# Attention block: completion semaphores of the stacked rope operands Q2, K2 and K3, kept per buffer parity

A Trainium2 kernel in raw Bass, reviewed for correctness before it was run.

## The reference

~~~python
import numpy as np
import jax
import jax.numpy as jnp
def _softmax(x, axis=-1):
    return jax.nn.softmax(x, axis=axis)
def _gelu(x):
    return jax.nn.gelu(x, approximate=True)
def _silu(x):
    return jax.nn.silu(x)
def _sigmoid(x):
    return jax.nn.sigmoid(x)
def _layernorm(x, axis=-1, eps=1e-05):
    m = jnp.mean(x, axis=axis, keepdims=True)
    v = jnp.var(x, axis=axis, keepdims=True)
    return (x - m) / jnp.sqrt(v + eps)
def _scatter_add(tgt, idx, src, axis=0):
    return tgt.at[idx].add(src)
def _segment_sum(src, seg, n):
    return jax.ops.segment_sum(src, seg, n)
kernel_name = 'mk_seq_postln_d2_jaxref_r8_47fc44'
def setup_inputs(seed: int=0):
    np.random.seed(seed)
    _w = jnp.asarray
    def _L0_attn_setup():
        import jax, jax.numpy as jnp
        import numpy as np
        import math
        H = 16
        DN = 128
        DR = 64
        DV = 128
        ROPE_BASE = 10000.0
        def _rope_cos_sin(seq_len, dim, dtype):
            inv_freq = 1.0 / ROPE_BASE ** (jnp.arange(0, dim, 2, dtype=jnp.float32) / dim)
            t = jnp.arange(seq_len, dtype=jnp.float32)
            freqs = t[:, None] * inv_freq[None, :]
            return (jnp.cos(freqs).astype(dtype), jnp.sin(freqs).astype(dtype))
        def _apply_rope(x, cos, sin):
            half = x.shape[-1] // 2
            x1, x2 = (x[..., :half], x[..., half:])
            c = cos[None, :, None, :]
            s = sin[None, :, None, :]
            return jnp.concatenate([x1 * c - x2 * s, x1 * s + x2 * c], axis=-1)
        key = jax.random.key(seed)
        ks = jax.random.split(key, 5)
        hidden = 256
        B, S = (1, 256)
        q_size = H * (DN + DR)
        v_size = H * DV
        std = 0.02
        return {'hidden_states': jax.random.normal(ks[0], (B, S, hidden), jnp.float32), 'Wq': jax.random.normal(ks[1], (q_size, hidden), jnp.float32) * std, 'Wk': jax.random.normal(ks[2], (q_size, hidden), jnp.float32) * std, 'Wv': jax.random.normal(ks[3], (v_size, hidden), jnp.float32) * std, 'Wo': jax.random.normal(ks[4], (hidden, v_size), jnp.float32) * std}
    _L0_attn_in = _L0_attn_setup()
    def _L0_ffn_setup():
        import jax, jax.numpy as jnp
        import numpy as np
        B, S, D, H = (4, 256, 256, 1024)
        def fwht(x):
            orig_shape = x.shape
            n = orig_shape[-1]
            x = x.reshape(-1, n)
            h = 1
            while h < n:
                xb = x.reshape(-1, n // (2 * h), 2, h)
                a = xb[:, :, 0, :]
                b = xb[:, :, 1, :]
                x = jnp.stack([a + b, a - b], axis=2).reshape(-1, n)
                h *= 2
            scale = jnp.asarray(1.0 / np.sqrt(n), dtype=x.dtype)
            return (x * scale).reshape(orig_shape)
        key = jax.random.key(seed)
        kx, k1, k2, k3 = jax.random.split(key, 4)
        x = jax.random.normal(kx, (B, S, D), dtype=jnp.float32)
        W1 = jax.random.normal(k1, (H, D), dtype=jnp.float32) * (1.0 / np.sqrt(D))
        W2 = jax.random.normal(k2, (D, H), dtype=jnp.float32) * (1.0 / np.sqrt(H))
        W3 = jax.random.normal(k3, (H, D), dtype=jnp.float32) * (1.0 / np.sqrt(D))
        return {'x': x, 'W1': W1, 'W2': W2, 'W3': W3}
    _L0_ffn_in = _L0_ffn_setup()
    def _L1_attn_setup():
        import jax, jax.numpy as jnp
        import numpy as np
        D = 256
        H = 8
        QK = D // 2
        FF = 1024
        CAP = 15.0
        EPS = 1e-06
        def _rmsnorm(x, w, eps=EPS):
            xf = x.astype(jnp.float32)
            var = jnp.mean(xf * xf, axis=-1, keepdims=True)
            return (w * xf * jax.lax.rsqrt(var + eps)).astype(x.dtype)
        def _soft_cap(x, cap=CAP):
            return cap * jnp.tanh(x / cap)
        def _mlstm_parallel(q, k, v, i_pre, f_pre):
            B, Hn, S, dqk = q.shape
            logfg = jax.nn.log_sigmoid(f_pre)
            Fcum = jnp.cumsum(logfg, axis=-1)
            Dmat = Fcum[..., :, None] - Fcum[..., None, :] + i_pre[..., None, :]
            causal = jnp.tril(jnp.ones((S, S), dtype=bool))
            Dmat = jnp.where(causal, Dmat, -jnp.inf)
            m = jnp.max(Dmat, axis=-1, keepdims=True)
            Smat = jnp.exp(Dmat - m)
            qk = jnp.einsum('bhsd,bhtd->bhst', q, k) / jnp.sqrt(jnp.float32(dqk))
            C = qk * Smat
            n = jnp.maximum(jnp.abs(jnp.sum(C, axis=-1, keepdims=True)), jnp.exp(-m))
            h = jnp.einsum('bhst,bhtd->bhsd', C / n, v)
            return h
        key = jax.random.key(seed)
        ks = jax.random.split(key, 17)
        sc = 0.02
        inp = {'x': jax.random.normal(ks[0], (2, 256, D), jnp.float32), 'norm1_w': jnp.ones((D,), jnp.float32), 'wq': jax.random.normal(ks[1], (D, QK), jnp.float32) * sc, 'wk': jax.random.normal(ks[2], (D, QK), jnp.float32) * sc, 'wv': jax.random.normal(ks[3], (D, D), jnp.float32) * sc, 'w_ig': jax.random.normal(ks[4], (D, H), jnp.float32) * sc, 'b_ig': jnp.zeros((H,), jnp.float32), 'w_fg': jax.random.normal(ks[5], (D, H), jnp.float32) * sc, 'b_fg': jnp.linspace(3.0, 6.0, H).astype(jnp.float32), 'w_og': jax.random.normal(ks[6], (D, D), jnp.float32) * sc, 'mh_w': jnp.ones((D,), jnp.float32), 'w_out': jax.random.normal(ks[7], (D, D), jnp.float32) * sc, 'norm2_w': jnp.ones((D,), jnp.float32), 'w_gate': jax.random.normal(ks[8], (D, FF), jnp.float32) * sc, 'w_up': jax.random.normal(ks[9], (D, FF), jnp.float32) * sc, 'w_down': jax.random.normal(ks[10], (FF, D), jnp.float32) * sc}
        return inp
    _L1_attn_in = _L1_attn_setup()
    def _L1_ffn_setup():
        import jax, jax.numpy as jnp
        import numpy as np
        HIDDEN = 256
        INTER = 1024
        B, S = (4, 128)
        def _qmatmul(x, w_int8, scale):
            y = jnp.einsum('bsh,ho->bso', x, w_int8.astype(x.dtype))
            return y * scale
        key = jax.random.key(seed)
        ks = jax.random.split(key, 7)
        x = jax.random.normal(ks[0], (B, S, HIDDEN), dtype=jnp.float32)
        w_gate = jax.random.randint(ks[1], (HIDDEN, INTER), -128, 128, dtype=jnp.int32).astype(jnp.int8)
        w_up = jax.random.randint(ks[2], (HIDDEN, INTER), -128, 128, dtype=jnp.int32).astype(jnp.int8)
        w_down = jax.random.randint(ks[3], (INTER, HIDDEN), -128, 128, dtype=jnp.int32).astype(jnp.int8)
        s_gate = jax.random.uniform(ks[4], (INTER,), dtype=jnp.float32) * 0.02 + 0.001
        s_up = jax.random.uniform(ks[5], (INTER,), dtype=jnp.float32) * 0.02 + 0.001
        s_down = jax.random.uniform(ks[6], (HIDDEN,), dtype=jnp.float32) * 0.02 + 0.001
        return {'x': x, 'w_gate': w_gate, 'w_up': w_up, 'w_down': w_down, 's_gate': s_gate, 's_up': s_up, 's_down': s_down}
    _L1_ffn_in = _L1_ffn_setup()
    _d = {'L0_attn_hidden_states': _L0_attn_in['hidden_states'], 'L0_attn_Wq': _L0_attn_in['Wq'], 'L0_attn_Wk': _L0_attn_in['Wk'], 'L0_attn_Wv': _L0_attn_in['Wv'], 'L0_attn_Wo': _L0_attn_in['Wo'], 'L0_ffn_W1': _L0_ffn_in['W1'], 'L0_ffn_W2': _L0_ffn_in['W2'], 'L0_ffn_W3': _L0_ffn_in['W3'], 'L1_attn_norm1_w': _L1_attn_in['norm1_w'], 'L1_attn_wq': _L1_attn_in['wq'], 'L1_attn_wk': _L1_attn_in['wk'], 'L1_attn_wv': _L1_attn_in['wv'], 'L1_attn_w_ig': _L1_attn_in['w_ig'], 'L1_attn_b_ig': _L1_attn_in['b_ig'], 'L1_attn_w_fg': _L1_attn_in['w_fg'], 'L1_attn_b_fg': _L1_attn_in['b_fg'], 'L1_attn_w_og': _L1_attn_in['w_og'], 'L1_attn_mh_w': _L1_attn_in['mh_w'], 'L1_attn_w_out': _L1_attn_in['w_out'], 'L1_attn_norm2_w': _L1_attn_in['norm2_w'], 'L1_attn_w_gate': _L1_attn_in['w_gate'], 'L1_attn_w_up': _L1_attn_in['w_up'], 'L1_attn_w_down': _L1_attn_in['w_down'], 'L1_ffn_w_gate': _L1_ffn_in['w_gate'], 'L1_ffn_w_up': _L1_ffn_in['w_up'], 'L1_ffn_w_down': _L1_ffn_in['w_down'], 'L1_ffn_s_gate': _L1_ffn_in['s_gate'], 'L1_ffn_s_up': _L1_ffn_in['s_up'], 'L1_ffn_s_down': _L1_ffn_in['s_down']}
    _x0 = _d['L0_attn_hidden_states']
    _d['L0_attn_hidden_states'] = jax.random.normal(jax.random.fold_in(jax.random.key(seed), 1), (4, 256, 256), dtype=_x0.dtype)
    del _x0
    return _d
def reference(L0_attn_hidden_states, L0_attn_Wq, L0_attn_Wk, L0_attn_Wv, L0_attn_Wo, L0_ffn_W1, L0_ffn_W2, L0_ffn_W3, L1_attn_norm1_w, L1_attn_wq, L1_attn_wk, L1_attn_wv, L1_attn_w_ig, L1_attn_b_ig, L1_attn_w_fg, L1_attn_b_fg, L1_attn_w_og, L1_attn_mh_w, L1_attn_w_out, L1_attn_norm2_w, L1_attn_w_gate, L1_attn_w_up, L1_attn_w_down, L1_ffn_w_gate, L1_ffn_w_up, L1_ffn_w_down, L1_ffn_s_gate, L1_ffn_s_up, L1_ffn_s_down):
    def _L0_attn_ref(hidden_states, Wq, Wk, Wv, Wo):
        import jax, jax.numpy as jnp
        import numpy as np
        import math
        H = 16
        DN = 128
        DR = 64
        DV = 128
        ROPE_BASE = 10000.0
        def _rope_cos_sin(seq_len, dim, dtype):
            inv_freq = 1.0 / ROPE_BASE ** (jnp.arange(0, dim, 2, dtype=jnp.float32) / dim)
            t = jnp.arange(seq_len, dtype=jnp.float32)
            freqs = t[:, None] * inv_freq[None, :]
            return (jnp.cos(freqs).astype(dtype), jnp.sin(freqs).astype(dtype))
        def _apply_rope(x, cos, sin):
            half = x.shape[-1] // 2
            x1, x2 = (x[..., :half], x[..., half:])
            c = cos[None, :, None, :]
            s = sin[None, :, None, :]
            return jnp.concatenate([x1 * c - x2 * s, x1 * s + x2 * c], axis=-1)
        B, S, _ = hidden_states.shape
        q = hidden_states @ Wq.T
        k = hidden_states @ Wk.T
        v = hidden_states @ Wv.T
        q_nope = q[:, :, :H * DN].reshape(B, S, H, DN)
        q_rope = q[:, :, H * DN:].reshape(B, S, H, DR)
        k_nope = k[:, :, :H * DN].reshape(B, S, H, DN)
        k_rope = k[:, :, H * DN:].reshape(B, S, H, DR)
        v = v.reshape(B, S, H, DV)
        cos, sin = _rope_cos_sin(S, DR, hidden_states.dtype)
        q_rope = _apply_rope(q_rope, cos, sin)
        k_rope = _apply_rope(k_rope, cos, sin)
        scores = jnp.einsum('bqhd,bkhd->bhqk', q_nope, k_nope) / math.sqrt(DN) + jnp.einsum('bqhd,bkhd->bhqk', q_rope, k_rope) / math.sqrt(DR)
        attn = jax.nn.softmax(scores, axis=-1)
        out = jnp.einsum('bhqk,bkhd->bqhd', attn, v)
        out = out.reshape(B, S, H * DV)
        return out @ Wo.T
    def _L0_ffn_ref(x, W1, W2, W3):
        import jax, jax.numpy as jnp
        import numpy as np
        B, S, D, H = (4, 256, 256, 1024)
        def fwht(x):
            orig_shape = x.shape
            n = orig_shape[-1]
            x = x.reshape(-1, n)
            h = 1
            while h < n:
                xb = x.reshape(-1, n // (2 * h), 2, h)
                a = xb[:, :, 0, :]
                b = xb[:, :, 1, :]
                x = jnp.stack([a + b, a - b], axis=2).reshape(-1, n)
                h *= 2
            scale = jnp.asarray(1.0 / np.sqrt(n), dtype=x.dtype)
            return (x * scale).reshape(orig_shape)
        up_gate = jnp.einsum('bsd,hd->bsh', x, W1)
        up_lin = jnp.einsum('bsd,hd->bsh', x, W3)
        hidden = jax.nn.silu(up_gate) * up_lin
        hidden = fwht(hidden)
        out = jnp.einsum('bsh,dh->bsd', hidden, W2)
        return out
    def _L1_attn_ref(x, norm1_w, wq, wk, wv, w_ig, b_ig, w_fg, b_fg, w_og, mh_w, w_out, norm2_w, w_gate, w_up, w_down):
        import jax, jax.numpy as jnp
        import numpy as np
        D = 256
        H = 8
        QK = D // 2
        FF = 1024
        CAP = 15.0
        EPS = 1e-06
        def _rmsnorm(x, w, eps=EPS):
            xf = x.astype(jnp.float32)
            var = jnp.mean(xf * xf, axis=-1, keepdims=True)
            return (w * xf * jax.lax.rsqrt(var + eps)).astype(x.dtype)
        def _soft_cap(x, cap=CAP):
            return cap * jnp.tanh(x / cap)
        def _mlstm_parallel(q, k, v, i_pre, f_pre):
            B, Hn, S, dqk = q.shape
            logfg = jax.nn.log_sigmoid(f_pre)
            Fcum = jnp.cumsum(logfg, axis=-1)
            Dmat = Fcum[..., :, None] - Fcum[..., None, :] + i_pre[..., None, :]
            causal = jnp.tril(jnp.ones((S, S), dtype=bool))
            Dmat = jnp.where(causal, Dmat, -jnp.inf)
            m = jnp.max(Dmat, axis=-1, keepdims=True)
            Smat = jnp.exp(Dmat - m)
            qk = jnp.einsum('bhsd,bhtd->bhst', q, k) / jnp.sqrt(jnp.float32(dqk))
            C = qk * Smat
            n = jnp.maximum(jnp.abs(jnp.sum(C, axis=-1, keepdims=True)), jnp.exp(-m))
            h = jnp.einsum('bhst,bhtd->bhsd', C / n, v)
            return h
        B, S, _ = x.shape
        dqk, dv = (QK // H, D // H)
        h_in = _rmsnorm(x, norm1_w)
        q = (h_in @ wq).reshape(B, S, H, dqk).transpose(0, 2, 1, 3)
        k = (h_in @ wk).reshape(B, S, H, dqk).transpose(0, 2, 1, 3)
        v = (h_in @ wv).reshape(B, S, H, dv).transpose(0, 2, 1, 3)
        o_pre = h_in @ w_og
        i_pre = _soft_cap(h_in @ w_ig + b_ig).transpose(0, 2, 1)
        f_pre = _soft_cap(h_in @ w_fg + b_fg).transpose(0, 2, 1)
        h = _mlstm_parallel(q, k, v, i_pre, f_pre)
        h = h.transpose(0, 2, 1, 3)
        hf = h.astype(jnp.float32)
        var = jnp.mean(hf * hf, axis=-1, keepdims=True)
        h_norm = hf * jax.lax.rsqrt(var + EPS) * mh_w.reshape(H, dv)
        h_norm = h_norm.reshape(B, S, D)
        h_out = jax.nn.sigmoid(o_pre) * h_norm
        x1 = x + h_out @ w_out
        h2 = _rmsnorm(x1, norm2_w)
        mlp = jax.nn.silu(h2 @ w_gate) * (h2 @ w_up) @ w_down
        return x1 + mlp
    def _L1_ffn_ref(x, w_gate, w_up, w_down, s_gate, s_up, s_down):
        import jax, jax.numpy as jnp
        import numpy as np
        HIDDEN = 256
        INTER = 1024
        B, S = (4, 128)
        def _qmatmul(x, w_int8, scale):
            y = jnp.einsum('bsh,ho->bso', x, w_int8.astype(x.dtype))
            return y * scale
        gate = jax.nn.silu(_qmatmul(x, w_gate, s_gate))
        up = _qmatmul(x, w_up, s_up)
        fuse = gate * up
        return _qmatmul(fuse, w_down, s_down)
    x = L0_attn_hidden_states
    x = _layernorm(x + _L0_attn_ref(x, L0_attn_Wq, L0_attn_Wk, L0_attn_Wv, L0_attn_Wo), axis=-1)
    x = _layernorm(x + _L0_ffn_ref(x, L0_ffn_W1, L0_ffn_W2, L0_ffn_W3), axis=-1)
    x = _layernorm(x + _L1_attn_ref(x, L1_attn_norm1_w, L1_attn_wq, L1_attn_wk, L1_attn_wv, L1_attn_w_ig, L1_attn_b_ig, L1_attn_w_fg, L1_attn_b_fg, L1_attn_w_og, L1_attn_mh_w, L1_attn_w_out, L1_attn_norm2_w, L1_attn_w_gate, L1_attn_w_up, L1_attn_w_down), axis=-1)
    x = _layernorm(x + _L1_ffn_ref(x, L1_ffn_w_gate, L1_ffn_w_up, L1_ffn_w_down, L1_ffn_s_gate, L1_ffn_s_up, L1_ffn_s_down), axis=-1)
    return x
_drawn_inputs = setup_inputs
def setup_inputs(seed=0):
    import zlib
    import numpy as np
    out = dict(_drawn_inputs(seed))
    spreads = {'L1_attn_norm1_w': (1.0, 0.2),
     'L1_attn_b_ig': (0.0, 0.8),
     'L1_attn_mh_w': (1.0, 0.6),
     'L1_attn_norm2_w': (1.0, 0.6)}
    factors = {'L0_attn_Wq': 8.0, 'L0_attn_Wk': 8.0, 'L1_attn_w_fg': 8.0, 'L1_attn_w_og': 3.001}
    for name, (base, spread) in spreads.items():
        noise = np.random.default_rng([zlib.crc32(name.encode()), seed]).standard_normal(out[name].shape)
        drawn = base * np.exp(spread * noise) if base else spread * noise
        out[name] = jnp.asarray(drawn.astype(out[name].dtype))
    for name, factor in factors.items():
        out[name] = (out[name] * factor).astype(out[name].dtype)
    return out
~~~

## The kernel before

This version failed with a semaphore race:

~~~text
SemaphoreRace: SP (I-105) increments semaphore 125:stack_q from 16 to 32 and is not ordered after PE (I-653)'s wait for it >= 16, which can be met by SP (I-84) (incremented it to 16) and also by this update: on hardware the wait may pass after either.
~~~

Parts that the change does not touch are left out, as marked.

~~~python
import math
import numpy as np
import concourse.bass as bass
from concourse import mybir
from contextlib import ExitStack
F32 = mybir.dt.float32
F32R = mybir.dt.float32r
I8 = mybir.dt.int8
ACT = mybir.ActivationFunctionType
ALU = mybir.AluOpType
AX = mybir.AxisListType
P = 128
B, S, D = 4, 256, 256
TOK = B * S
KT = D // P
TT = S // P
H, DN, DR, DV = 16, 128, 64, 128
HG = 4
NG = H // HG
SLOTS = NG * B
PIECE = 512
GP = 10
RING = 5
FF = 1024
FT = FF // P
SCALE = 1.0 / math.sqrt(DN)
LN_EPS = 1e-5
def attention(nc, keep, x_tok, x_T, w_att, w_ffn0, w2_raw, rope, ident_d, had_d):
    xTh, xTl, WBh, WBl, xres, ident = (keep[k] for k in ("xTh", "xTl", "WBh", "WBl", "xres", "ident"))
    QKh, QKl = keep["QKh"], keep["QKl"]
    rope_f = keep["stage"][:, 0:4 * PIECE].rearrange("p (a n) -> p a n", n=PIECE)
    with ExitStack() as ctx:
        def sb(name, shape, dt):
            return ctx.enter_context(nc.sbuf_tensor(name, shape, dt))
        def pb(name, shape, dt=F32):
            return ctx.enter_context(nc.psum_tensor(name, shape, dt))
        def sem(name):
            return ctx.enter_context(nc.semaphore(name))
        Vh = sb("Vh", [P, 2, TT, PIECE], F32R)
        Vl = sb("Vl", [P, 2, TT, PIECE], F32R)
        Q2 = sb("Q2", [P, 2, HG, S], F32R)
        K2 = sb("K2", [P, 2, HG, S], F32R)
        K3 = sb("K3", [P, 2, HG, S], F32R)
        rot_h = sb("rot_h", [P, 2, 2, S], F32R)
        rot_l = sb("rot_l", [P, 2, 2, S], F32R)
        OTh = sb("OTh", [P, 2, HG, S], F32R)
        OTl = sb("OTl", [P, 2, HG, S], F32R)
        PTh = sb("PTh", [P, 2, TT, S], F32R)
        PTl = sb("PTl", [P, 2, TT, S], F32R)
        raw = sb("raw", [P, RING, PIECE], F32)
        WOh, WOl = sb("WOh", [P, 2, PIECE], F32R), sb("WOl", [P, 2, PIECE], F32R)
        w2t = sb("w2t", [P, FT, D], F32)
        x_raw = w2t[:, :, :].rearrange("p (b t) n -> p b t n", b=B)
        had = keep["stage"][:, 4 * PIECE + D:4 * PIECE + D + P]
        stats = sb("stats0", [P, B - 1, TT, 6], F32)
        mv = sb("mv0", [P, B - 1, TT, 2], F32)
        vare = sb("vare0", [P, B - 1, TT], F32)
        rstd = sb("rstd0", [P, B - 1, TT], F32)
        mhalf = sb("mhalf0", [P, TT], F32)
        tables = sb("tables", [P, 2, 2, S], F32)
        probs = sb("probs", [P, 2, TT, S], F32)
        rmax = sb("rmax", [P, 2, TT], F32)
        nmax = sb("nmax", [P, 2, TT], F32)
        rsum = sb("rsum", [P, 2, TT], F32)
        rinv = sb("rinv", [P, 2, TT], F32)
        scr_q = nc.dram_tensor("scr_q", (2, 4, 32, HG, S), F32).ap()
        scr_k = nc.dram_tensor("scr_k", (2, 4, 32, HG, S), F32).ap()
        SC = [pb(f"SC{i}", [P, TT, S]) for i in range(2)]
        PT = pb("PT", [P, TT, S])
        O = pb("O", [P, 2 * S])
        PJ = [pb(f"PJ{i}", [P, 2 * S]) for i in range(3)]
        OUT = pb("OUT", [P, TT, D])
        BANK = [1, 2, 0, 1, 2, 0, 0, 1]
        x_in = [sem(f"x_in{b}") for b in range(B)]
        tab_in = sem("tab_in")
        res_in = sem("res_in")
        x_hi = sem("x_hi")
        x_split = sem("x_split")
        raw_in = [sem(f"raw_in{i}") for i in range(RING)]
        w_hi = sem("w_hi")
        w_split = sem("w_split")
        piece_ready = sem("piece_ready")
        rope_ready = sem("rope_ready")
        part_hi = sem("part_hi")
        part_split = sem("part_split")
        rope_prod = sem("rope_prod")
        rope_sum = sem("rope_sum")
        rope_hi = sem("rope_hi")
        rope_lo = sem("rope_lo")
        spill_q = sem("spill_q")
        spill_k = sem("spill_k")
        stack_q = sem("stack_q")
        stack_k = sem("stack_k")
        scores_ready = sem("scores_ready")
        rmax_ready = sem("rmax_ready")
        nmax_ready = sem("nmax_ready")
        exp_ready = sem("exp_ready")
        rinv_ready = sem("rinv_ready")
        probs_ready = sem("probs_ready")
        pT_ready = sem("pT_ready")
        pT_hi = sem("pT_hi")
        pT_split = sem("pT_split")
        head_ready = sem("head_ready")
        oT_hi = sem("oT_hi")
        oT_split = sem("oT_split")
        out_ready = sem("out_ready")
        acc_done = sem("acc_done")
        w2_in = sem("w2_in")
        tiles_done = sem("tiles_done")
        tail_ready = sem("tail_ready")
        tail_hi = sem("tail_hi")
        had_split = sem("had_split")
        xt_split = sem("xt_split")
        mh_set = sem("mh_set")
        ln_stats = sem("ln_stats")
        ln_aggr = sem("ln_aggr")
        ln_var = sem("ln_var")
        rstd_ready = sem("rstd_ready")
        x_new = sem("x_new")
        def weights(i, hi):
            return (WBh if hi else WBl)[:, i, :] if i < 8 else (WOh if hi else WOl)[:, i - 8, :]
        place, spare, butterflies = list(range(FT)), FT, []
        for step in (1, 2, 4):
            for i in range(FT):
                if not i & step:
                    a, b = place[i], place[i + step]
                    butterflies += [(spare, a, b, ALU.add), (b, a, b, ALU.subtract)]
                    place[i], spare = spare, a
        ORDER = [([2], [3]), ([4], [5]), ([], []), ([6], [7])]
        ROPE_STEP = 2
        EARLY_MAX = (0, 1, 2)
        ACC_STEP = 1
        TAIL = [(0, 1), (2,), (3, 4), (5,)]
        def w2_tile(i):
            return w2t[:, i, :] if i < FT else keep["stage"][:, 4 * PIECE:4 * PIECE + D]
        def w_down(hi, i):
            return (QKh if hi else QKl)[:, 0, i, :]
        def x_chunk(hi, c):
            return (xTh if hi else xTl)[:, :, c * S:(c + 1) * S]
        block = ctx.enter_context(nc.Block())
        @block.sync
        def _(sp):
            def spill(s, k, i):
                scr, spilled = ((scr_q, spill_q), (scr_k, spill_k))[i]
                for part, src, done in ((0, rot_h, rope_hi), (1, rot_l, rope_lo)):
                    sp.wait_ge(done, 2 * s + i + 1)
                    for half in range(2):
                        sp.dma_start(scr[k % 2, 2 * part + half].rearrange("p j n -> j p n"),
                                     src[:, i, half, :].bitcast(F32)).then_inc(spilled, 16)
            def fill(s, k):
                par = k % 2
                if k > 1:
                    sp.wait_ge(scores_ready, 4 * (s - 1))
                sp.wait_ge(spill_q, 64 * (s + 1))
                sp.dma_start(Q2[:, par, :, :].bitcast(F32),
                             scr_q[par].rearrange("r p j n -> (r p) j n")).then_inc(stack_q, 16)
                sp.wait_ge(spill_k, 64 * (s + 1))
                for dst, r in ((K2, 0), (K3, 2)):
                    for half in range(2):
                        sp.dma_start(dst[64 * half:64 * half + 64, par, :, :].bitcast(F32),
                                     scr_k[par, r:r + 2].rearrange("r p j n -> (r p) j n")).then_inc(stack_k, 16)
            def load_x(b):
                sp.dma_start(x_raw[:, b, :, :], x_T.rearrange("(t p) (b n) -> b p t n", p=P, b=B)[b]).then_inc(x_in[b], 16)
            def load_first(i):
                sp.dma_start(raw[:, i, :], w_att[0, :, i, :]).then_inc(raw_in[i], 16)
            load_x(0)
            load_first(0)
            load_first(1)
            sp.dma_start(tables[:, :, :, :], rope).then_inc(tab_in, 16)
            for i in range(2, RING):
                load_first(i)
            sp.dma_start(ident[:, :], ident_d).then_inc(tab_in, 16)
            load_x(1)
            for i in range(RING):
                sp.wait_ge(w_split, i + 1)
                sp.dma_start(raw[:, i, :], w_att[0, :, RING + i, :]).then_inc(raw_in[i], 16)
                if i == 1:
                    spill(0, 0, 0)
                if i == 3:
                    spill(0, 0, 1)
            fill(0, 0)
            load_x(2)
            load_x(3)
            spill(1, 1, 0)
            spill(1, 1, 1)
            fill(1, 1)
            sp.dma_start(had, had_d).then_inc(w2_in, 16)
            sp.dma_start(xres[:, :, :], x_tok.rearrange("(t p) d -> p t d", p=P)).then_inc(res_in, 16)
            def emit(s, k, g):
                last_group = k == 13 or k == 14
                pieces = FT if last_group else GP
                def load(i):
                    src = w_ffn0[:, i, :] if last_group else w_att[g + 1, :, i, :]
                    sp.dma_start(raw[:, i % RING, :], src).then_inc(raw_in[i % RING], 16)
                if k % 4 == 1:
                    for i in range(RING):
                        sp.wait_ge(w_split, GP * (g + 1) - RING + i + 1)
                        sp.wait_ge(raw_in[i], 32)
                        load(i)
                if k < 14:
                    spill(s + 2, k + 2, 0)
                    spill(s + 2, k + 2, 1)
                    fill(s + 2, k + 2)
                if k % 4 == 2:
                    for i in range(RING, pieces):
                        sp.wait_ge(w_split, GP * (g + 1) + i - RING + 1)
                        sp.wait_ge(raw_in[i % RING], 48)
                        load(i)
            sp.wait_ge(x_split, B)
            sp.dma_start(w2t[:, :, :].rearrange("p (a b) d -> p a (b d)", b=2), w2_raw).then_inc(w2_in, 16)
            for s in (0, 1):
                emit(s, s, 0)
            with sp.Fori(0, NG - 2) as g:
                for k in range(2, 6):
                    emit(4 * g + k, k, g + k // 4)
            for s in range(10, SLOTS):
                emit(s, s, s // 4)
        @block.tensor
        def _(pe):
            def three(out, lhs, rhs):
                n = len(lhs)
                for i, ((ah, al), (bh, bl)) in enumerate(zip(lhs, rhs)):
                    pe.matmul(out, ah, bh, start=(i == 0), stop=False)
                    pe.matmul(out, ah, bl, start=False, stop=False)
                    last = pe.matmul(out, al, bh, start=False, stop=(i == n - 1))
                return last
            def project(out, p, toks):
                for c in range(2):
                    w = slice((2 * (p % 2) + c) * P, (2 * (p % 2) + c + 1) * P)
                    at = 2 * (p // 2)
                    last = three(out[:, c * S:(c + 1) * S], [(WBh[:, at + t, w], WBl[:, at + t, w]) for t in range(KT)],
                                 [(xTh[:, t, toks], xTl[:, t, toks]) for t in range(KT)])
                return last
            def rope_piece(s, k, p):
                b = k % 4
                if p == 0:
                    pe.wait_ge(x_split, b + 1)
                    if b == 0:
                        pe.wait_ge(w_split, GP * (s // 4 if isinstance(s, int) else group[0]) + 2)
                if k == 1 and p == 0:
                    pe.wait_ge(part_split, 6)
                elif k:
                    pe.wait_ge(part_split, 6 * (s - 1) + 2 + p)
                project(PJ[BANK[p]], p, slice(b * S, b * S + S)).then_inc(rope_ready, 1)
            def bank_free(s, k, p):
                if p == 2 and k:
                    pe.wait_ge(part_split, 6 * s - 1)
                if p == 3:
                    if k < 2:
                        pe.wait_ge(rope_prod, 2 * s + 1)
                    else:
                        pe.wait_ge(part_split, 6 * s)
                if p == 4:
                    pe.wait_ge(rope_prod, 2 * s + 2)
                if p == 5:
                    pe.wait_ge(part_split, 6 * s + 1)
                if p == 6:
                    pe.wait_ge(part_split, 6 * s + 4)
                if p == 7:
                    if k in (0, 15):
                        pe.wait_ge(part_split, 6 * s + 2)
                    else:
                        pe.wait_ge(rope_prod, 2 * s + 3)
            def piece(s, k, p):
                b = k % 4
                out = PJ[BANK[p]]
                bank_free(s, k, p)
                if b == 0 and p % 2 == 0:
                    pe.wait_ge(w_split, GP * (s // 4 if isinstance(s, int) else group[0]) + 2 + p)
                if p < 6:
                    last = project(out, p, slice(b * S, b * S + S))
                else:
                    rows = slice(b * S + (p - 6) * P, b * S + (p - 5) * P)
                    last = three(out[:, :], [(xTh[:, t, rows], xTl[:, t, rows]) for t in range(KT)],
                                 [(WBh[:, 6 + t, :], WBl[:, 6 + t, :]) for t in range(KT)])
                last.then_inc(piece_ready, 1)
            def scores(s, k, j):
                u, par, bank = 4 * s + j, k % 2, SC[j % 2]
                if j == 0:
                    pe.wait_ge(stack_q, 16 * (s + 1))
                    pe.wait_ge(stack_k, 64 * (s + 1))
                pe.wait_ge(part_split, 6 * s + j + 1)
                if k > 0 or j >= 2:
                    pe.wait_ge(exp_ready, u - 1)
                for t in range(TT):
                    q, keys = slice(t * P, (t + 1) * P), slice(S, 2 * S)
                    out = bank[:, t, :]
                    pe.matmul(out, QKh[:, par, j, q], QKh[:, par, j, keys], start=True, stop=False)
                    pe.matmul(out, QKh[:, par, j, q], QKl[:, par, j, keys], start=False, stop=False)
                    pe.matmul(out, QKl[:, par, j, q], QKh[:, par, j, keys], start=False, stop=False)
                    pe.matmul(out, Q2[:, par, j, q], K2[:, par, j, :], start=False, stop=False)
                    last = pe.matmul(out, Q2[:, par, j, q], K3[:, par, j, :], start=False, stop=True)
                last.then_inc(scores_ready, 1)
            def turn_probs(u, j, first):
                pe.wait_ge(probs_ready, u + 1)
                if not first:
                    pe.wait_ge(pT_split, u)
                for t in range(TT):
                    for c in range(TT):
                        last = pe.transpose(PT[:, c, t * P:(t + 1) * P], probs[:, j % 2, t, c * P:(c + 1) * P],
                                            ident[:, :])
                last.then_inc(pT_ready, 1)
            def values(u, s, k, j, first):
                if j == 0:
                    pe.wait_ge(part_split, 6 * s + 6)
                pe.wait_ge(pT_split, u + 1)
                if not first:
                    pe.wait_ge(oT_split, u)
                heads = slice(j * DV, (j + 1) * DV)
                last = three(O[:, 0:S], [(Vh[:, k % 2, t, heads], Vl[:, k % 2, t, heads]) for t in range(TT)],
                             [(PTh[:, j % 2, t, :], PTl[:, j % 2, t, :]) for t in range(TT)])
                last.then_inc(head_ready, 1)
            def output(s, k, first):
                if k % 4 == 0:
                    pe.wait_ge(w_split, GP * ((s // 4 if isinstance(s, int) else group[0]) + 1))
                pe.wait_ge(oT_split, 4 * s + 4)
                if not first:
                    pe.wait_ge(acc_done, s)
                for t in range(TT):
                    rows = slice(t * P, (t + 1) * P)
                    last = three(OUT[:, t, :], [(OTh[:, k % 2, j, rows], OTl[:, k % 2, j, rows]) for j in range(HG)],
                                 [(WOh[:, j // 2, (j % 2) * D:(j % 2 + 1) * D],
                                   WOl[:, j // 2, (j % 2) * D:(j % 2 + 1) * D]) for j in range(HG)])
                last.then_inc(out_ready, 1)
            def tail(q):
                bank = PJ[q % 3]
                if q < 3:
                    pe.wait_ge(part_split, 6 * SLOTS)
                else:
                    pe.wait_ge(tail_hi, q - 2)
                if q < 4:
                    pe.wait_ge(w2_in, 32)
                    pe.wait_ge(tiles_done, len(butterflies))
                    for i in range(2):
                        last = pe.matmul(bank[:, i * D:(i + 1) * D], had, w2_tile(place[2 * q + i]),
                                         start=True, stop=True)
                else:
                    pe.wait_ge(x_new, q - 3)
                    for f in range(KT):
                        for t in range(TT):
                            last = pe.transpose(bank[:, f * S + t * P:f * S + (t + 1) * P],
                                                xres[:, TT * (q - 4) + t, f * P:(f + 1) * P], ident[:, :])
                last.then_inc(tail_ready, 1)
            def emit(s, k):
                for j in range(HG):
                    u = 4 * s + j
                    scores(s, k, j)
                    if j == ROPE_STEP and k < 14:
                        rope_piece(s + 2, k + 2, 0)
                    if k < 15:
                        for p in ORDER[j][0]:
                            piece(s + 1, k + 1, p)
                    if k > 0 or j >= 1:
                        turn_probs(u - 1, (j - 1) % 4, first=(k == 0 and j == 1))
                    if j == ROPE_STEP and k < 14:
                        rope_piece(s + 2, k + 2, 1)
                    if k < 15:
                        for p in ORDER[j][1]:
                            piece(s + 1, k + 1, p)
                    if j == 3 and k > 0:
                        output(s - 1, k - 1, first=(k == 1))
                    if k > 0 or j >= 2:
                        back = (s, k) if j >= 2 else (s - 1, k - 1)
                        values(u - 2, *back, (j - 2) % 4, first=(k == 0 and j == 2))
                    if k == 15:
                        for q in TAIL[j]:
                            tail(q)
            group = [0]
            for p in range(2):
                rope_piece(0, 0, p)
            for p in range(2, 8):
                piece(0, 0, p)
            for p in range(2):
                rope_piece(1, 1, p)
            for s in (0, 1):
                emit(s, s)
            with pe.Fori(0, NG - 1) as g:
                group[0] = g + 1
                for k in range(2, 6):
                    emit(4 * g + k, k)
            for s in (14, 15):
                emit(s, s)
            last_u = 4 * SLOTS - 1
            turn_probs(last_u, 3, False)
            values(last_u - 1, SLOTS - 1, 15, 2, False)
            values(last_u, SLOTS - 1, 15, 3, False)
            tail(6)
            output(SLOTS - 1, 15, False)
        def part_dst(k, p, hi):
            if p < 6:
                return (QKh if hi else QKl)[:, k % 2, p - 2, :]
            return (Vh if hi else Vl)[:, k % 2, p - 6, :]
        def plan(text):
            return [(word[0], int(word[1:])) for word in text.split()]
        START_ACT = plan("x0 w0 w1 w2 w3 p0 w4 p2 w5 p1 w6 p3 w7 p4 p5 p6 x1 p7 r0 r1 w8 w9 x2 x3")
        START_DVE = plan("x0 w0 w1 p0 w2 w3 p1 w4 p2 w5 w6 p3 w7 p4 p5 p6 x1 p7 r0 r1 w8 w9 x2 x3")
        @block.scalar
        def _(act):
            def part(s, k, p):
                if p < 2:
                    act.wait_ge(rope_sum, 4 * s + 2 * p + 2)
                    if k > 0:
                        act.wait_ge(spill_k if p else spill_q, 64 * s)
                    act.activation(rot_h[:, p, :, :], rope_f[:, 2 + p, :], ACT.Copy).then_inc(rope_hi, 1)
                else:
                    act.wait_ge(piece_ready, 6 * s + p - 1)
                    act.activation(part_dst(k, p, True), PJ[BANK[p]][:, :], ACT.Copy).then_inc(part_hi, 1)
            def exps(u, j):
                act.wait_ge(nmax_ready, u + 1)
                for t in range(TT):
                    last = act.activation(probs[:, j % 2, t, :], SC[j % 2][:, t, :], ACT.Exp, scale=SCALE,
                                          bias=nmax[:, j % 2, t:t + 1], accum_out=rsum[:, j % 2, t:t + 1])
                last.then_inc(exp_ready, 1)
            def pT(u, j):
                act.wait_ge(pT_ready, u + 1)
                act.activation(PTh[:, j % 2, :, :], PT[:, :, :], ACT.Copy).then_inc(pT_hi, 1)
            def oT(u, k, j):
                act.wait_ge(head_ready, u + 1)
                act.activation(OTh[:, k % 2, j, :], O[:, 0:S], ACT.Copy).then_inc(oT_hi, 1)
            def weight_piece(i, g, free):
                act.wait_ge(*free)
                act.wait_ge(raw_in[i % RING], 32 * g + 16 * (i // RING + 1))
                act.activation(weights(i, True), raw[:, i % RING, :], ACT.Copy).then_inc(w_hi, 1)
            def tail(q):
                act.wait_ge(tail_ready, q + 1)
                if q < 4:
                    act.wait_ge(rope_lo, 2 * SLOTS)
                    act.activation(rope_f[:, q, :], PJ[q % 3][:, :], ACT.Copy)
                    act.activation(w_down(True, q), PJ[q % 3][:, :], ACT.Copy).then_inc(tail_hi, 1)
                else:
                    act.activation(x_chunk(True, q - 4), PJ[q % 3][:, :].rearrange("p (t n) -> p t n", t=KT),
                                   ACT.Copy).then_inc(tail_hi, 1)
            REPLACED = [(0, 1), (2, 3), (4, 5), (6, 7)]
            def emit(s, k, g):
                for j in range(HG):
                    u = 4 * s + j
                    if k > 0 or j >= 2:
                        act.wait_ge(pT_ready, u - 1)
                    exps(u, j)
                    if k < 15:
                        for p in ORDER[j][0]:
                            part(s + 1, k + 1, p)
                    if j == ROPE_STEP + 1 and k < 14:
                        part(s + 2, k + 2, 0)
                    if k > 0 or j >= 1:
                        pT(u - 1, (j - 1) % 4)
                    if k < 15:
                        for p in ORDER[j][1]:
                            part(s + 1, k + 1, p)
                    if j == ROPE_STEP + 1 and k < 14:
                        part(s + 2, k + 2, 1)
                    if k > 0 or j >= 2:
                        oT(u - 2, k if j >= 2 else k - 1, (j - 2) % 4)
                    if k == 15:
                        for q in TAIL[j]:
                            tail(q)
                    if k % 4 == 2:
                        for i in REPLACED[j]:
                            if i < 2:
                                weight_piece(i, g + 1, (rope_ready, 2 * (s + 1) + 2))
                            else:
                                weight_piece(i, g + 1, (piece_ready, 6 * (s + 1) + i - i % 2))
                    if k == 5 and j == 0:
                        for i in (8, 9):
                            weight_piece(i, g, (out_ready, s - 1))
            for what, i in START_ACT:
                if what == "x":
                    act.wait_ge(x_in[i], 16)
                    act.activation(x_chunk(True, i), x_raw[:, i, :, :], ACT.Copy).then_inc(x_hi, 1)
                elif what == "w":
                    act.wait_ge(raw_in[i % RING], 16 * (i // RING + 1))
                    act.activation(weights(i, True), raw[:, i % RING, :], ACT.Copy).then_inc(w_hi, 1)
                elif what == "r":
                    part(1, 1, i)
                else:
                    part(0, 0, i)
            for s in (0, 1):
                emit(s, s, 0)
            with act.Fori(0, NG - 1) as g:
                for k in range(2, 6):
                    emit(4 * g + k, k, g + k // 4)
# ... lines 482 to 692 left out
N_LN = {0: 1 - B, 1: 1, 3: 1 + B, 4: 1 + 2 * B}
N_RMS = {1: 0, 2: B}
N_T = {0: 1 - B, 1: 1, 2: 1 + B, 3: 1 + 2 * B}
N_ADD = {1: 0, 3: B, 4: 2 * B}
HM, DQ, DH = 8, 16, 32
CAP = 15.0
RMS_EPS = 1e-6
BIG = 1e30
LP = 5
C_N1, C_MH, C_N2, C_SG, C_SU, C_LO, C_SIGN = 0, 2, 4, 6, 14, 22, 23
N_COLS = 24
PAIR = 64 + DH + 1
WIDE = 96 + P
def layers(nc, keep, wl_d, wg_d, bg_d, cols_d, mask_d, wm_d, w8_d, sdown_d, out_d):
    xTh, xTl, WBh, WBl, xres, ident, stage, QKh, QKl = (
        keep[k] for k in ("xTh", "xTl", "WBh", "WBl", "xres", "ident", "stage", "QKh", "QKl"))
    with ExitStack() as ctx:
        def sb(name, shape, dt=F32):
            return ctx.enter_context(nc.sbuf_tensor(name, shape, dt))
        def pb(name, shape=(P, 512)):
            return ctx.enter_context(nc.psum_tensor(name, list(shape), F32))
        def sem(name):
            return ctx.enter_context(nc.semaphore(name))
# ... lines 716 to 719 left out
        WI = sb("WI", [P, 12, PIECE], F32R)
# ... lines 721 to 754 left out
        A = [a[:, :].rearrange("p (h n) -> p h n", h=HM) for a in (stage, stage1)]
        og_v = x1[:, :, :].rearrange("p (c t) d -> p c t d", c=B)
        scr_m = nc.dram_tensor("scr_m", (B, 32, S), F32).ap()
        UG = [pb(f"UG{i}") for i in range(4)]
        OUTS = pb("OUTS", (P, 2, 512))
        TB = pb("TB")
        X = pb("X")
# ... lines 762 to 849 left out
        W_COL = {1: C_N1, 2: C_N2}
# ... lines 851 to 873 left out
        LAG = 3
        T_STEP = {0: 5, 1: 6, 3: 5, 4: FT}
        AFTER = {0: 1, 1: 3, 2: 4}
        BEFORE = {0: 0, 1: 2, 2: 3}
# ... lines 878 to 1012 left out
        AT = dict(take=0, squares=2, norm_a=2, norm_b=4, heads_T=5, hoT_hi=7, hoT_lo=7, out=7,
                  ssq=3, xs=3, T=4, hi=5)
        MLP_PIECES = (3, 2, 2)
# ... lines 1016 to 1025 left out
        KIND_OF = {1: 0, 3: 1, 4: 2}
# ... lines 1027 to 1525 left out
def _layout(i):
# ... lines 1527 to 1561 left out
    tab = np.tile(np.stack([np.cos(angle).T, np.sin(angle).T]), (1, HG, 1)).transpose(1, 0, 2)
# ... lines 1563 to 1567 left out
    return {
# ... lines 1569 to 1572 left out
        "bg_d": np.tile(pad(np.stack([L1["b_ig"], L1["b_fg"]]), 0, 32).T, (B, 1)),
# ... lines 1574 to 1581 left out
def build(nc, out_d, x_tok, x_T, w_att, w_ffn0, w2_raw, rope, ident_d, had_d, **later):
    with ExitStack() as ctx:
        def sb(name, shape, dt):
            return ctx.enter_context(nc.sbuf_tensor(name, shape, dt))
# ... lines 1586 to 1594 left out
def kernel(**inputs):
# ... lines 1596 to 1599 left out
    args = {n: nc.dram_tensor("in_" + n, a.shape, mybir.dt.from_np(a.dtype), kind="ExternalInput").ap()
            for n, a in arrays.items()}
    out = nc.dram_tensor("out_x", (TOK, D), F32, kind="ExternalOutput").ap()
# ... lines 1603 to 1606 left out
~~~

## The change

The rotated query and key parts are spilled to DRAM and loaded back, stacked, into the double-buffered tiles Q2, K2 and K3. The fills of consecutive slots can be in flight together, so one shared completion count cannot say which fill has landed. The change gives each buffer half its own `stack_q[par]` and `stack_k[par]` and rewrites the waits in `scores` to count only fills of that parity. A half is refilled only after the scores that read it, so each increment follows the wait before it.

~~~diff
--- before.py
+++ after.py
@@ -88,10 +88,10 @@
         rope_hi = sem("rope_hi")
         rope_lo = sem("rope_lo")
         spill_q = sem("spill_q")
         spill_k = sem("spill_k")
-        stack_q = sem("stack_q")
-        stack_k = sem("stack_k")
+        stack_q = [sem(f"stack_q{i}") for i in range(2)]
+        stack_k = [sem(f"stack_k{i}") for i in range(2)]
         scores_ready = sem("scores_ready")
         rmax_ready = sem("rmax_ready")
         nmax_ready = sem("nmax_ready")
         exp_ready = sem("exp_ready")
@@ -152,14 +152,14 @@
                 if k > 1:
                     sp.wait_ge(scores_ready, 4 * (s - 1))
                 sp.wait_ge(spill_q, 64 * (s + 1))
                 sp.dma_start(Q2[:, par, :, :].bitcast(F32),
-                             scr_q[par].rearrange("r p j n -> (r p) j n")).then_inc(stack_q, 16)
+                             scr_q[par].rearrange("r p j n -> (r p) j n")).then_inc(stack_q[par], 16)
                 sp.wait_ge(spill_k, 64 * (s + 1))
                 for dst, r in ((K2, 0), (K3, 2)):
                     for half in range(2):
                         sp.dma_start(dst[64 * half:64 * half + 64, par, :, :].bitcast(F32),
-                                     scr_k[par, r:r + 2].rearrange("r p j n -> (r p) j n")).then_inc(stack_k, 16)
+                                     scr_k[par, r:r + 2].rearrange("r p j n -> (r p) j n")).then_inc(stack_k[par], 16)
             def load_x(b):
                 sp.dma_start(x_raw[:, b, :, :], x_T.rearrange("(t p) (b n) -> b p t n", p=P, b=B)[b]).then_inc(x_in[b], 16)
             def load_first(i):
                 sp.dma_start(raw[:, i, :], w_att[0, :, i, :]).then_inc(raw_in[i], 16)
@@ -276,10 +276,10 @@
                 last.then_inc(piece_ready, 1)
             def scores(s, k, j):
                 u, par, bank = 4 * s + j, k % 2, SC[j % 2]
                 if j == 0:
-                    pe.wait_ge(stack_q, 16 * (s + 1))
-                    pe.wait_ge(stack_k, 64 * (s + 1))
+                    pe.wait_ge(stack_q[par], 8 * (s - par) + 16)
+                    pe.wait_ge(stack_k[par], 32 * (s - par) + 64)
                 pe.wait_ge(part_split, 6 * s + j + 1)
                 if k > 0 or j >= 2:
                     pe.wait_ge(exp_ready, u - 1)
                 for t in range(TT):
~~~

## The check

The check is the build for the chip, then a run in the instruction-level simulator with its race detector on. The run must end, and the outputs must be finite and agree with the reference within bounds. The ways it can end:

A. it passes
B. a data race: two accesses to the same memory (SBUF, PSUM or DRAM) that nothing orders, a PSUM bank conflict among them
C. a semaphore race: a wait that different increments can meet, or an increment or clear that is not ordered with a wait and can change what the wait sees
D. deadlock or hang: instructions wait on each other for ever, whether the build finds the cycle, the simulator stops, or the run times out
E. NaN or inf turns up in an output or on the way
F. wrong values: finite, but they differ from the reference by more than the check allows
G. a read of memory that was never written or still holds another tile's data, or an access out of bounds
H. the build refuses the kernel: no space, an operand or instruction that the hardware rules do not allow, or a check of the builder such as low-precision accumulation
I. the chip stops the program with an error

## The review, before the run

**The changed semaphores.** Fills of one parity add 16 to `stack_q[par]` and 4 × 16 to `stack_k[par]`.
- The waits `8 * (s - par) + 16` and `32 * (s - par) + 64` give 16/64 at s = 0 and 1, 32/128 at s = 2 and 3, and 48/192 at s = 4. These match the increments.
- In the loops s = 4g + k has the parity of k, so `par = k % 2` is right.
- The next increment on a parity, in `fill(s + 2)`, follows `sp.wait_ge(scores_ready, 4 * (s - 1))` with s + 2 in place of s. That is every score of slot s, so it comes after PE's wait. The reported race is closed.
- The Trainium skill's page "DMA: Bandwidth & Descriptors" asks for one semaphore per in-flight slot, and this is that.

**Buffers behind them.**
- Q2/K2/K3 reuse is covered by the same `scores_ready` wait.
- `scr_q`/`scr_k` are overwritten by `spill(s + 2)`. It needs `rope_hi` of s + 2, which needs `rope_piece(s + 2, ...)`, which PE issues after its stack waits for slot s. Safe.
- `spill_q`/`spill_k` are awaited only at multiples of 64 in the visible code. The next spill follows ACT's wait through `rope_hi`, and SP's own wait by program order. Safe.
- The stacked product is right: Q2 holds hi and lo, K2 holds hi twice, K3 holds lo twice.

**PSUM banks PJ.** In steady state bank 0 serves p2, p5, p6. Bank 1 serves p3, the next slot's r0, then p7. Bank 2 serves p4 and the next slot's r1. Each `bank_free` count names the last reader, including the k = 0, 1 and 15 cases. The tail's `tail_hi` counts also fit.

**Weight ring against the rope spills: least trust.** This is a three-way order among SP, ACT and the ring. Slot 2 is the first with k % 4 == 2.

`raw_in[0]` reaches 16 and 32 in the prologue. SP's `emit(1)` loads piece 0 of the next group, giving 48. Piece 5 would give 64, and it is loaded only in SP's `emit(2)`, under `if k % 4 == 2: for i in range(RING, pieces)`.

That block stands after `spill(s + 2, k + 2, 0)`, the second spill and `fill(s + 2, k + 2)`. So SP must first pass `sp.wait_ge(done, 2 * s + i + 1)` for slot 4, which is `rope_hi >= 9`.

The ninth `rope_hi` comes from ACT's `part(4, 4, 0)`. ACT runs it in `emit(2)` under `if j == ROPE_STEP + 1 and k < 14`, which is j = 3.

At the end of j = 2, ACT runs `REPLACED[2] = (4, 5)`. Piece 4 is in the ring, since `raw_in[4]` is 48. Piece 5 waits for `raw_in[0] >= 32 * 1 + 16 * 2`, which is 64.

ACT therefore waits at j = 2 for a load that SP has queued behind a spill, and that spill waits for ACT's j = 3. Both engines run in program order, and no other load increments `raw_in[0]`. The cycle is closed, and PE and the rest starve behind it.

Even with the spill aside, `fill(4, 4)` needs `scores_ready >= 12`, the score of j = 3 in slot 2. That too stands before the load.

The earlier failure arose at `fill(1, 1)`, well before slot 2, so it would have hidden this. The change leaves this order alone.

**Other weights.** Pieces 0 to 4 are loaded in slot 1 before SP's spills, so j = 0 and j = 1 are fine. Pieces 8 and 9 are taken at k = 5, later than the stall.

**Remaining doubt.** The vector and GpSimd streams and the layer code are not shown. A race in slots 0 to 2 there could be reported first.

Chances: A 4%, B 3%, C 4%, D 85%, E 1%, F 1%, G 1%, H 1%, I 0%.

Forecast: D

## The result

The version deadlocked.

~~~text
DeadlockException: Deadlock detected!
simulate(): machine quiescent with 12 timeline(s) still parked — deadlock:
  core 0 I-1377: parked on SemWait { wait: SyncWait { sync_type: semaphore, id: 118, ant_name: Some("part_split"), wait_mode: sem_ge_reg, wait_value: None, wait_reg: Some("PE_tmp_1373") }, receive_overhead_ns: 12 }
  core 0 I-184: parked on SemWait { wait: SyncWait { sync_type: semaphore, id: 121, ant_name: Some("rope_hi"), wait_mode: sem_ge_reg, wait_value: None, wait_reg: Some("SP_tmp_181") }, receive_overhead_ns: 0 }
  core 0 I-2815: parked on SemWait { wait: SyncWait { sync_type: semaphore, id: 108, ant_name: Some("raw_in0"), wait_mode: sem_ge_reg, wait_value: None, wait_reg: Some("Activation_tmp_2812") }, receive_overhead_ns: 8 }
  core 0 I-2818: parked on DeviceAcquire { device: Engine { engine: Activation, component: WAIT_STAGE }, role: OTHER, parts: DeviceParts { mask: 65535, mode: 0 } }
  core 0 I-3547: parked on SemWait { wait: SyncWait { sync_type: semaphore, id: 117, ant_name: Some("part_hi"), wait_mode: sem_ge_reg, wait_value: None, wait_reg: Some("DVE_tmp_3544") }, receive_overhead_ns: 7 }
  core 0 I-3549: parked on DeviceAcquire { device: Engine { engine: DVE, component: WAIT_STAGE }, role: OTHER, parts: DeviceParts { mask: 65535, mode: 0 } }
  core 0 I-3551: parked on DeviceAcquire { device: Engine { engine: DVE, component: WAIT_STAGE }, role: OTHER, parts: DeviceParts { mask: 65535, mode: 0 } }
  core 0 I-3552: parked on DeviceAcquire { device: Engine { engine: DVE, component: WAIT_STAGE }, role: OTHER, parts: DeviceParts { mask: 65535, mode: 0 } }
  core 0 I-3554: parked on DeviceAcquire { device: Engine { engine: DVE, component: WAIT_STAGE }, role: OTHER, parts: DeviceParts { mask: 65535, mode: 0 } }
  core 0 I-3556: parked on DeviceAcquire { device: Engine { engine: DVE, component: WAIT_STAGE }, role: OTHER, parts: DeviceParts { mask: 65535, mode: 0 } }
  core 0 I-4223: parked on SemWait { wait: SyncWait { sync_type: semaphore, id: 113, ant_name: Some("w_hi"), wait_mode: sem_ge_reg, wait_value: None, wait_reg: Some("Pool_tmp_4220") }, receive_overhead_ns: 35 }
  core 0 I-8087: parked on DeviceAcquire { device: Engine { engine: Pool, component: WAIT_STAGE }, role: OTHER, parts: DeviceParts { mask: 65535, mode: 0 } }
  Core 0: ACT waits for SP, SP waits for ACT.
  The program has branches, so an instruction said to be still to come may never run.
[cut]
~~~

## The repair

A later version passed the same check. Against the failing version:

~~~diff
--- before.py
+++ after.py
@@ -191,27 +191,27 @@
                 pieces = FT if last_group else GP
                 def load(i):
                     src = w_ffn0[:, i, :] if last_group else w_att[g + 1, :, i, :]
                     sp.dma_start(raw[:, i % RING, :], src).then_inc(raw_in[i % RING], 16)
                 if k % 4 == 1:
                     for i in range(RING):
                         sp.wait_ge(w_split, GP * (g + 1) - RING + i + 1)
                         sp.wait_ge(raw_in[i], 32)
                         load(i)
-                if k < 14:
-                    spill(s + 2, k + 2, 0)
-                    spill(s + 2, k + 2, 1)
-                    fill(s + 2, k + 2)
                 if k % 4 == 2:
                     for i in range(RING, pieces):
                         sp.wait_ge(w_split, GP * (g + 1) + i - RING + 1)
                         sp.wait_ge(raw_in[i % RING], 48)
                         load(i)
+                if k < 14:
+                    spill(s + 2, k + 2, 0)
+                    spill(s + 2, k + 2, 1)
+                    fill(s + 2, k + 2)
             sp.wait_ge(x_split, B)
             sp.dma_start(w2t[:, :, :].rearrange("p (a b) d -> p a (b d)", b=2), w2_raw).then_inc(w2_in, 16)
             for s in (0, 1):
                 emit(s, s, 0)
             with sp.Fori(0, NG - 2) as g:
                 for k in range(2, 6):
                     emit(4 * g + k, k, g + k // 4)
             for s in range(10, SLOTS):
                 emit(s, s, s // 4)
~~~

## Which parts matter

Each of these was run through the same check:

- only the part of the repair at lines 200 to 203 (from `if k < 14:`) of the failing version: deadlocked, as before
- only the part of the repair at lines 209 to 209 (from `sp.wait_ge(x_split, B)`) of the failing version: failed with a data race ("RaceCondition: Single-core race (core 0) / WRITE(scr_q) without proper synchronization with prior op READ(scr_q) that updates stack_q0 to 32, but this WRITE only waited on stack_q0 >= 16. Both are SDMA packets (numbered per (queue, engine) ring, over the whole run, in the order their producers registered them): prior is packets on HWDGE queue of SP (qSPDynamicHW) engines 0,1,2,3,4,5,6,7,8,9,10,11,12,13,14,15 (#53 on engine 0); current is packets on HWDGE queue of SP (qSPDynamicHW) engines 0,1,2,3 (#58 on engine 0): the two DMAs spray these bytes over the")

## Why

**The fault.** SP and ACT each hold back, later in their own program, the step that the other is waiting for. It first bites in slot 2, the first slot with `k % 4 == 2`.

**SP's order in `emit(2)`.** SP runs `spill(s + 2, k + 2, 0)`, the second spill and `fill(s + 2, k + 2)` first. Only after them comes the loop `for i in range(RING, pieces)`, which loads weight pieces 5 to 9. The spill for slot 4 opens with `sp.wait_ge(done, 2 * s + i + 1)`, which is `rope_hi >= 9`.

**ACT's order in `emit(2)`.** At the end of j = 2 ACT takes `REPLACED[2]`, pieces 4 and 5. The ninth `rope_hi` comes from `part(4, 4, 0)`, which stands later, in j = 3, under `if j == ROPE_STEP + 1 and k < 14`.

**The arithmetic.** The prologue brings `raw_in[0]` to 32, and piece 0 of the next group, loaded in SP's `emit(1)`, brings it to 48. ACT's wait for piece 5 is `32 * g + 16 * (i // RING + 1)` with g = 1, which is 64. In the printed code only SP's load of piece 5 gives that.

So ACT stands before `part(4, 4, 0)` and needs the load. SP stands before the load and needs `part(4, 4, 0)`. The message names the same pair: ACT parked on `raw_in0`, SP on `rope_hi`, "ACT waits for SP, SP waits for ACT." Both waits take their value from a register, as waits inside the `Fori` loops would.

PE on `part_split`, DVE on `part_hi` and Pool on `w_hi` fit engines starved by ACT.

**The change under review.** The per-parity `stack_q` and `stack_k` did not create this cycle; the order of `emit` is the same in both versions. The earlier race arose at the second increment of `stack_q`, in `fill(1, 1)`. That report is gone, and the run now reaches the deadlock.

**The repair.** It moves four lines, from `if k < 14:` to `fill(s + 2, k + 2)`, below the ring loads. Within `emit(2)`, loads 5 to 9 then wait only for `w_split` 11 to 15 and for `raw_in` counts of 48. Those follow from pieces 0 to 4, which ACT takes before piece 5. SP loads piece 5, ACT reaches j = 3, and `rope_hi` reaches 9. This cures the cycle rather than hiding it.

**The parts.** Neither half of the move works alone.
- Deleting the early block alone still deadlocked. By the code that is a different stall: nothing spills slot 2, so `spill_q` stops at 128, while ACT's `part(3, 3, 0)` needs `64 * s`, which is 192. That message is not printed.
- Adding the late block alone issues every spill and fill in SP's `emit` twice; those of slots 0 and 1, in the prologue, are still issued once. The run ended in a race on `scr_q`. By the count, the read that takes `stack_q0` to 32 is slot 2's first fill, and the repeated spill of slot 2 overwrites its source. That comes before slot 2's weight loads, so the run says nothing about the cycle.

**Not settled.** The message prints no wait values, so piece 5 and slot 4 come from counting. The code that raises `w_split` and `part_split` is left out.

## On a chip

The same program would hang on a chip, because the cycle lies in the order of the two instruction streams and does not depend on timing. This rests on the code and on the Trainium skill's page "Debugging Trainium Hangs", which gives an unsatisfiable set of semaphore waits as one cause of hangs; no chip run is shown.

## The review in hindsight

The review named the cause and chose the right letter. The deciding step was to place both sides of the wait in program order: "ACT therefore waits at j = 2 for a load that SP has queued behind a spill, and that spill waits for ACT's j = 3." The numbers 64 for `raw_in[0]` and 9 for `rope_hi` were worked out there. It also saw that the reordered block was untouched by the change and that the earlier race had hidden it.

One supporting remark is weaker than it reads: "Even with the spill aside, `fill(4, 4)` needs `scores_ready >= 12`". By the visible waits, PE's score of j = 3 in slot 2 needs `exp_ready >= 10` and `part_split >= 16`. ACT's share of both comes before it parks. That wait would probably be met, so it closes no second cycle.

## What to carry to other kernels

When a fix removes an early failure, trace on past the old stopping point, because the order behind it has not yet been run. On an in-order queue that carries several streams, write down for each wait what stands behind it in that queue, and check whether the engine that must satisfy the wait first needs one of those later items. If the repair is a reordering, move the whole block and check every wait again in the new order: here deleting the early copy alone deadlocked, and adding the late copy alone raced.
